# A change to a kernel

A Trainium2 kernel in raw Bass. Each change is traced through the code before it is run; then its result is given, and at the end why.

## The inputs

From the reference program:

~~~python
kernel_name = 'mk_xattn_ffn_d4_seqx_r8_16f22b'
~~~

The reference program's inputs, by name, type and shape:

~~~text
x: float32 [32, 128, 128]
ctx_1024: float32 [32, 128, 128]
mask_BxS2_ff1: float32 [32, 128]
mask_1x1xSxS2_bk0: bool [1, 1, 128, 128]
L0_xattn_Wq: float32 [128, 128]
L0_xattn_bq: float32 [128]
L0_xattn_Wk: float32 [128, 128]
L0_xattn_bk: float32 [128]
L0_xattn_Wv: float32 [128, 128]
L0_xattn_bv: float32 [128]
L0_xattn_Wo: float32 [128, 128]
L0_xattn_bo: float32 [128]
L0_ffn_gate_W: float32 [8, 128]
L0_ffn_expert_W: float32 [8, 128, 128]
L0_ffn_out_W: float32 [128, 128]
L1_xattn_wq: float32 [128, 128]
L1_xattn_wk: float32 [128, 128]
L1_xattn_wv: float32 [128, 128]
L1_xattn_ln_gamma: float32 [128]
L1_xattn_ln_beta: float32 [128]
L1_xattn_dense_w: float32 [128, 128]
L1_xattn_dense_b: float32 [128]
L1_ffn_Wg: float32 [8, 128]
L1_ffn_W1: float32 [8, 128, 512]
L1_ffn_b1: float32 [8, 512]
L1_ffn_W2: float32 [8, 512, 128]
L1_ffn_b2: float32 [8, 128]
L2_xattn_W_q: float32 [128, 128]
L2_xattn_b_q: float32 [128]
L2_xattn_W_k: float32 [128, 128]
L2_xattn_b_k: float32 [128]
L2_xattn_W_v: float32 [128, 128]
L2_xattn_b_v: float32 [128]
L2_xattn_W_o: float32 [128, 128]
L2_xattn_b_o: float32 [128]
L2_ffn_centroid: float32 [8, 128]
L2_ffn_Wg: float32 [8, 128, 342]
L2_ffn_bg: float32 [8, 342]
L2_ffn_W1: float32 [8, 128, 342]
L2_ffn_b1: float32 [8, 342]
L2_ffn_W2: float32 [8, 342, 128]
L2_ffn_b2: float32 [8, 128]
L3_xattn_Wq: float32 [1024, 128]
L3_xattn_bq: float32 [1024]
L3_xattn_Wk: float32 [1024, 128]
L3_xattn_bk: float32 [1024]
L3_xattn_Wv: float32 [1024, 128]
L3_xattn_bv: float32 [1024]
L3_xattn_Wo: float32 [128, 1024]
L3_xattn_bo: float32 [128]
L3_ffn_gate_w: float32 [8, 128]
L3_ffn_We: float32 [8, 128, 128]
~~~

## The kernel

This version passes the check below. Parts that the changes do not touch are left out, as marked.

~~~python
from contextlib import ExitStack
import concourse.bass as bass
from concourse import mybir
F32 = mybir.dt.float32
BF16 = mybir.dt.bfloat16
U8 = mybir.dt.uint8
I32 = mybir.dt.int32
ALU = mybir.AluOpType
ACT = mybir.ActivationFunctionType
AX = mybir.AxisListType
P = 128
B = 32
G = 4
NG = B // G
W = G * P
H = 16
DH = P // H
E = 8
# ... lines 19 to 27 left out
    def take(self, shape, dtype=F32):
        n = 1
        for s in shape:
            n *= s
        words = n if dtype == F32 else (n + 1) // 2
        words = (words + 15) // 16 * 16
        piece = self.tensor[:, self.at:self.at + words]
        self.at += words
        assert self.at <= self.words, self.at
        return self.shaped(piece, shape, n, dtype)
# ... lines 38 to 50 left out
def program(nc, t, out):
    ctx = ExitStack()
    with ctx:
# ... lines 54 to 58 left out
        mean = sb("mean", [P, B])
        var_eps = sb("var_eps", [P, B])
        rstd = sb("rstd", [P, B])
        ident = sb("ident", [P, P])
# ... lines 63 to 72 left out
        gates = {l: sb(f"gate{l}", [P, E]) for l in range(4)}
# ... lines 74 to 82 left out
        arena = Arena(sb("arena", [P, ARENA]), ARENA)
        pair = ctx.enter_context(nc.psum_tensor("pair", [P, 1024], F32))
        quad = ctx.enter_context(nc.psum_tensor("quad", [P, 2048], F32))
        single = [ctx.enter_context(nc.psum_tensor(f"single{i}", [P, 512], F32))[:] for i in range(2)]
        bank = [pair[:, 0:512], pair[:, 512:1024]] + [quad[:, 512 * i:512 * i + 512] for i in range(4)] + single
# ... lines 88 to 92 left out
        fw_in = {l: sem(f"fw_in{l}") for l in range(4)}
# ... lines 94 to 114 left out
        def mask_banks(pe, banks, masks):
            for r in range(2):
                rows = slice(64 * r, 64 * r + 64)
# ... lines 118 to 127 left out
        def load_sync(sp):
# ... lines 129 to 151 left out
            sp.dma_start(outw0[:], t["outw0"]).then_inc(fw_in[0], 16)
            sp.dma_start(gates[1][:], t["gate1"]).then_inc(fw_in[1], 16)
            sp.dma_start(wide[:, 0:4096], t["w1_1"]).then_inc(fw_in[1], 16)
            sp.dma_start(wide[:, 4096:8192], t["w2_1"]).then_inc(fw_in[1], 16)
            sp.dma_start(gates[2][:], t["gate2"]).then_inc(fw_in[0], 16)
            sp.dma_start(gates[3][:], t["gate3"]).then_inc(fw_in[3], 16)
            sp.dma_start(we3, t["we3"]).then_inc(fw_in[3], 16)
# ... lines 159 to 209 left out
        def rstd_of(pool, first):
            return pool.tensor_tensor(rstd[:, ds(first, G)], var_eps[:, ds(first, G)], neg_half[:], ALU.pow)
# ... lines 212 to 218 left out
        def first_rstd(pool, g):
            pool.wait_ge(setup_v, g + 1)
            rstd_of(pool, g * G).then_inc(setup_r, 1)
# ... lines 222 to 238 left out
        UNIT = 2 * G
        by_tile = nc.dram_tensor("tokens_by_expert", [E * REGION + E * P, ROW], F32).ap()
        done = nc.dram_tensor("outputs_by_choice", [2 * B * P, P], F32).ap()
# ... lines 242 to 249 left out
        d2, z2, key, sel1, sel2, sel, pos = (arena.hold([UNIT, E]) for _ in range(7))
# ... lines 251 to 336 left out
        def small_heads(l, phase):
# ... lines 338 to 350 left out
            ctxT = [arena.take([W]) for _ in range(2)]
            xn = [arena.take([G, P]) for _ in range(2)]
            xb = [arena.take([G, P]) for _ in range(2)]
            attnT = [arena.take([G, P]) for _ in range(2)]
            xnT = arena.take([W])
# ... lines 356 to 375 left out
            def load_ctx(sp, g):
                if g >= 2:
                    sp.wait_ge(s["v_mm"], g - 1)
                sp.dma_start(ctxT[g % 2], t["ctxT"][:, g * W:(g + 1) * W]).then_inc(s[f"ctx_in{g % 2}"], 16)
# ... lines 380 to 397 left out
            def tensor(pe):
                def turn_rows(g):
                    pe.wait_ge(s["xr_ready"], g + 1)
                    pe.wait_ge(s["k_evac"], min(g + 4, NG))
                    pe.wait_ge(s["x_done"], g + 1)
                    for j in range(G):
                        mm = pe.transpose(M[:, j * P:(j + 1) * P], xr[:, g * G + j, 0:P], ident[:])
                    mm.then_inc(s["rt_ready"], 1)
                def logits(g):
                    pe.wait_ge(s["rt_copied"], g + 1)
                    for j in range(G):
                        mm = pe.matmul(lg_part[:, j * E:(j + 1) * E], xrT[:, j * P:(j + 1) * P], gates[2][:],
                                       start=True, stop=True)
                    return mm
# ... lines 412 to 414 left out
                def turn(g):
                    pe.wait_ge(s["xn_ready"], g + 1)
                    if g >= 2:
                        pe.wait_ge(s["x_done"], g - 2)
                    elif g == 1:
                        pe.wait_ge(s["xnT_ready"], 1)
                    for j in range(G):
                        mm = pe.transpose(M[:, j * P:(j + 1) * P], xn[g % 2][:, j, :], ident[:])
                    mm.then_inc(s["tr_ready"], 1)
                def project_k(g, to):
                    pe.wait_ge(s[f"ctx_in{g % 2}"], 16 * (g // 2 + 1))
                    if g >= 2:
                        pe.wait_ge(s["xnT_ready"], g + 1)
                    pe.matmul(to, wk[:], ctxT[g % 2], start=True, stop=True).then_inc(s["k_ready"], 1)
                def project_q(g, to):
                    pe.wait_ge(s["xnT_ready"], g + 1)
# ... lines 431 to 434 left out
                    pe.matmul(to, wq[:], xnT, start=True, stop=True).then_inc(s["q_ready"], 1)
# ... lines 436 to 453 left out
                def scores(m, p):
# ... lines 455 to 458 left out
                    for r in range(2):
                        rows = strip(2 * p + r)
# ... lines 461 to 566 left out
            def scalar(act):
# ... lines 568 to 573 left out
                def evac_turn(g):
                    act.wait_ge(s["tr_ready"], g + 1)
                    if g >= 1:
                        act.wait_ge(s["q_ready"], g)
                    act.activation(xnT, M[:], ACT.Copy).then_inc(s["xnT_ready"], 1)
# ... lines 579 to 582 left out
                def evac_v(g, src):
# ... lines 584 to 586 left out
                    act.activation(diagonal(values[g % 2]),
                                   src.rearrange("p (c a e) -> p c a e", a=4, e=DH), ACT.Copy).then_inc(s["v_evac"], 1)
                def evac_rows(g):
                    act.wait_ge(s["rt_ready"], g + 1)
                    act.activation(xrT, M[:], ACT.Copy).then_inc(s["rt_copied"], 1)
                def turned_max(m):
                    act.wait_ge(s["mt_ready"], m + 1)
                    act.activation(mts[m % 2], O[:, 256:320].bitcast(BF16), ACT.Copy).then_inc(s["mts_ready"], 1)
# ... lines 595 to 597 left out
                act.activation(vcol, ident[:], ACT.Identity, bias=acol[l][:, 3:4], scale=0.0).then_inc(s["vcol_ready"], 1)
                if l == 2:
                    act.activation(cT2, gates[2][:], ACT.Square).then_inc(s["c_squared"], 1)
# ... lines 601 to 628 left out
            def vector(dve):
                def normed(g):
                    if l == 0:
                        dve.wait_ge(setup_r, g + 1)
                    if g >= 2:
                        dve.wait_ge(s["tr_ready"], g - 1)
                    for j in range(G):
                        n = g * G + j
                        mm = dve.tensor_scalar(xn[g % 2][:, j, :], x[:, n, :], mean[:, n:n + 1], rstd[:, n:n + 1],
                                               ALU.subtract, ALU.mult)
                    mm.then_inc(s["xn_ready"], 1)
# ... lines 640 to 643 left out
                def split_max(m):
# ... lines 645 to 649 left out
                    dve.scalar_tensor_tensor(out=lanes[:, :, 4:8], in0=wide_mx, scalar=-1.0, in1=lanes[:, :, 0:4],
                                             op0=ALU.mult, op1=ALU.subtract).then_inc(s["mhl_ready"], 1)
# ... lines 652 to 663 left out
                def route(k, slot):
# ... lines 665 to 671 left out
                    else:
                        find_rows(dve, k).then_inc(s["rows_ready"], 1)
                def rows_normal(g):
                    dve.wait_ge(s["rstd_ready"], g + 1)
# ... lines 676 to 752 left out
            def gpsimd(pool):
# ... lines 754 to 805 left out
                else:
                    for n in range(N):
# ... lines 808 to 816 left out
                        if j == 3 and g >= 1:
                            pool.wait_ge(s["stats_ready"], g)
                            rstd_of(pool, (g - 1) * G).then_inc(s["rstd_ready"], 1)
                        if n >= 16:
                            pool.wait_ge(s["rows_ready"], (n - 16) // UNIT + 1)
# ... lines 822 to 831 left out
        def rank_below(dve, logits, cmp, cmp2, rank, below, n=G):
# ... lines 833 to 847 left out
        def narrow(l, phase):
# ... lines 849 to 856 left out
            xn = [arena.take([G, P]) for _ in range(2)]
            xnT = arena.take([NG, W])
            logits, z, z2, ez, key, sel, sel2 = (arena.take([B, E]) for _ in range(7))
# ... lines 860 to 869 left out
            lg_bank = bank[7][:, 0:B * E]
# ... lines 871 to 881 left out
            def tensor(pe):
                def turn(g):
                    pe.wait_ge(s["xn_ready"], g + 1)
                    for j in range(G):
                        mm = pe.transpose(bank[g % 2][:, j * P:(j + 1) * P], xn[g % 2][:, j, :], ident[:])
                    mm.then_inc(s["tr_ready"], 1)
                def logits_of(g):
                    pe.wait_ge(s["xnT_ready"], g + 1)
# ... lines 890 to 893 left out
                    mm.then_inc(s["logits_ready"], 1)
                pe.wait_ge(fw_in[l], 16 * fw_loads[l])
# ... lines 896 to 924 left out
            def scalar(act):
                if l == 0:
                    act.wait_ge(s["fold_ready"], 1)
                    act.activation(folded.rearrange("p e m -> p (e m)"), bank[4][:, 0:2 * P], ACT.Copy).then_inc(s["folded"], 1)
                for g in range(NG):
                    act.wait_ge(s["tr_ready"], g + 1)
                    act.activation(xnT[:, g, :], bank[g % 2], ACT.Copy).then_inc(s["xnT_ready"], 1)
                act.wait_ge(s["logits_copied"], 1)
                act.activation(ez, z, ACT.Exp).then_inc(s["exp_ready"], 1)
# ... lines 934 to 947 left out
            def vector(dve):
                def normed(g):
                    if g >= 2:
                        dve.wait_ge(s["tr_ready"], g - 1)
                    for j in range(G):
                        n = g * G + j
                        mm = dve.tensor_scalar(xn[g % 2][:, j, :], x[:, n, :], mean[:, n:n + 1], rstd[:, n:n + 1],
                                               ALU.subtract, ALU.mult)
                    mm.then_inc(s["xn_ready"], 1)
# ... lines 957 to 986 left out
                dve.wait_ge(s["logits_ready"], NG)
# ... lines 988 to 995 left out
                dve.wait_ge(s["exp_ready"], 1)
# ... lines 997 to 1044 left out
            def gpsimd(pool):
                if l == 0:
                    for g in range(NG):
                        pool.wait_ge(s["stats_ready"], g + 1)
                        rstd_of(pool, g * G)
# ... lines 1050 to 1058 left out
                barrier(pool, phase)
            return sync, tensor, scalar, vector, gpsimd
        def linear_attention(phase):
            RING = 5
            s = twin_sems("pipelines", (
# ... lines 1064 to 1069 stand in the diff
            EPS_K = EPS_1 = 1e-6
            LOADS = 4 + 3 + 2 + 1
            arena.restart()
            ctxT = [arena.take([W]) for _ in range(2)]
            xn, xnT = arena.take([G, P]), arena.take([W])
            proj = [[arena.take([G, P]) for _ in range(3)] for _ in range(2)]
            v_wide = [arena.take([G, KW]) for _ in range(2)]
            qT = [arena.take([W]) for _ in range(2)]
            kvx = [arena.take([G, KW]) for _ in range(2)]
            att = [arena.take([G, P]) for _ in range(2)]
            attT = arena.take([W])
# ... lines 1081 to 1087 left out
            bnx, aggx = arena.take([G, 6]), arena.take([G, 2])
            gb, gcol = arena.take([3, P]), arena.take([2])
            em, em2 = arena.take([B]), arena.take([B])
            block_mask = arena.take([KW])
            w = arena.take([4, P])
# ... lines 1093 to 1100 stand in the diff
                here = 0 <= i < NG
# ... lines 1102 to 1115 stand in the diff
                    pe.wait_ge(ring_free[b], n)
                return ring[b]
            def ring_read(eng, key):
                b, _, serial = place[key]
                eng.wait_ge(s["ring_ready"], serial)
                return ring[b]
            def ring_copied(eng, key):
                b, n, _ = place[key]
                eng.wait_ge(ring_free[b], n + 1)
            def emptied(key):
                return ring_free[place[key][0]]
# ... lines 1127 to 1130 left out
            def sync(sp):
# ... lines 1132 to 1139 left out
                for g in range(NG):
                    if g >= 2:
                        sp.wait_ge(s["proj_ready"], 3 * (g - 1))
                    sp.dma_start(ctxT[g % 2], t["ctxT"][:, g * W:(g + 1) * W]).then_inc(s[f"ctx_in{g % 2}"], 16)
                barrier(sp, phase)
            def tensor(pe):
                def turn(g):
                    pe.wait_ge(s["xn_ready"], g + 1)
                    dst = ring_take(pe, ("turn", g))
                    for j in range(G):
                        mm = pe.transpose(dst[:, j * P:(j + 1) * P], xn[:, j, :], ident[:])
                    mm.then_inc(s["ring_ready"], 1)
                def project(g):
                    pe.wait_ge(s[f"ctx_in{g % 2}"], 16 * (g // 2 + 1))
                    for i, (n, dst, src) in enumerate(((1, K, ctxT[g % 2]), (2, V, ctxT[g % 2]), (0, Q, xnT))):
                        if n == 0:
                            ring_copied(pe, ("turn", g))
                        if g >= 1:
                            pe.wait_ge(s["proj_free"], 3 * (g - 1) + i + 1)
                        for j in range(G):
                            mm = pe.matmul(dst[:, j * P:(j + 1) * P], src[:, j * P:(j + 1) * P], w[:, n, :],
                                           start=True, stop=True)
                        mm.then_inc(s["proj_ready"], 1)
                def turn_q(g):
                    pe.wait_ge(s["proj_free"], 3 * g + 3)
                    dst = ring_take(pe, ("q", g))
                    for j in range(G):
                        mm = pe.transpose(dst[:, j * P:(j + 1) * P], proj[g % 2][0][:, j, :], ident[:])
                    mm.then_inc(s["ring_ready"], 1)
                def keys_values(g):
                    pe.wait_ge(s["k_final"], g + 1)
                    pe.wait_ge(s["v_ready"], g + 1)
                    for c in range(2):
                        dst = ring_take(pe, ("kv", g, c))
                        for a in range(2):
                            mm = pe.matmul(dst[:, a * KW:(a + 1) * KW], proj[g % 2][1][:, 2 * c + a, :],
                                           v_wide[g % 2][:, 2 * c + a, :], start=True, stop=True)
                        mm.then_inc(s["ring_ready"], 1)
                def attend(g):
                    pe.wait_ge(s["qT_ready"], g + 1)
                    pe.wait_ge(s["kv_masked"], g + 1)
                    for c in range(2):
                        dst = ring_take(pe, ("att", g, c))
                        for a in range(2):
                            j = 2 * c + a
                            mm = pe.matmul(dst[:, a * KW:(a + 1) * KW], qT[g % 2][:, j * P:(j + 1) * P],
                                           kvx[g % 2][:, j, :], start=True, stop=True)
                        mm.then_inc(s["ring_ready"], 1)
                def lift(g, j):
                    if j == 0:
                        pe.wait_ge(s["att_normed"], g + 1)
                    for c in range(2):
                        dst = ring_take(pe, ("swap", g, j, c))
                        for e in range(4):
                            mm = pe.transpose(dst[0:H, e * P:(e + 1) * P],
                                              att[g % 2][:, j, :].rearrange("p (h e) -> p h e", h=H)[:, :, 4 * c + e],
                                              ident[:])
                        mm.then_inc(s["ring_ready"], 1)
                def regroup(g):
                    dst = ring_take(pe, ("attT", g))
                    for j in range(G):
                        for c in range(2):
                            ring_copied(pe, ("swap", g, j, c))
                        pe.nop(nofuse=True)
                        for k in range(DH):
                            mm = pe.transpose(dst[:, j * P + k * H:j * P + (k + 1) * H], swap[0:H, j, k, :],
                                              ident[0:H, 0:H])
                    mm.then_inc(s["ring_ready"], 1)
                def output(g):
                    dst = ring_take(pe, ("y", g))
                    pe.matmul(dst, ones[0:1, :], gb[0:1, 2, :].unsqueeze(1).broadcast_to([1, G, P]),
                              start=True, stop=False, skip_group_check=True)
                    ring_copied(pe, ("attT", g))
                    for j in range(G):
# ... lines 1214 to 1221 stand in the diff
                        lift(i - 1, 0)
                    if 0 <= i + 1 < NG:
                        if i + 1 == 0:
                            pe.wait_ge(ww_in, 16 * LOADS)
# ... lines 1226 to 1231 stand in the diff
                    if 0 <= i < NG:
# ... lines 1233 to 1238 stand in the diff
                        regroup(i - 1)
                barrier(pe, phase)
            def scalar(act):
                def keep_turn(g):
                    src = ring_read(act, ("turn", g))
                    if g >= 1:
                        act.wait_ge(s["proj_ready"], 3 * (g - 1) + 3)
                    act.activation(xnT, src, ACT.Copy).then_inc(emptied(("turn", g)), 1)
                def normed(g):
                    act.wait_ge(s["rs_ready"], g + 1)
                    for i, src in ((1, K), (2, V), (0, Q)):
                        for j in range(G):
                            c = i * G + j
                            mm = act.activation(proj[g % 2][i][:, j, :], src[:, j * P:(j + 1) * P], ACT.Identity,
                                                bias=nm[g % 2][:, c:c + 1], scale=rs[g % 2][:, c:c + 1])
                        mm.then_inc(s["proj_free"], 1)
                def keep_q(g):
                    src = ring_read(act, ("q", g))
                    act.activation(qT[g % 2], src, ACT.Relu, bias=gcol[:, 1:2], scale=gcol[:, 0:1]
                                   ).then_inc(emptied(("q", g)), 1)
                def keep_swap(g, j, c):
                    src = ring_read(act, ("swap", g, j, c))
                    act.activation(swapped(j, c), src[0:H, :].rearrange("p (e n) -> p e n", e=4), ACT.Copy
                                   ).then_inc(emptied(("swap", g, j, c)), 1)
                def keep_attT(g):
                    src = ring_read(act, ("attT", g))
# ... lines 1265 to 1270 stand in the diff
                    for j in range(G):
                        mm = act.activation(y[g % 2][:, j, :], src[:, j * P:(j + 1) * P], ACT.Identity,
# ... lines 1273 to 1279 stand in the diff
                        for j, c in ((0, 0), (0, 1), (1, 0)):
# ... lines 1281 to 1286 stand in the diff
                    if 0 <= i + 1 < NG:
                        normed(i + 1)
                    if 0 <= i - 1 < NG:
# ... lines 1290 to 1295 stand in the diff
                    if g >= 1:
                        ring_read(dve, ("turn", g - 1))
                    for j in range(G):
                        n = g * G + j
                        mm = dve.tensor_scalar(xn[:, j, :], x[:, n, :], mean[:, n:n + 1], rstd[:, n:n + 1],
                                               ALU.subtract, ALU.mult)
                    mm.then_inc(s["xn_ready"], 1)
                def moments(g):
                    for serial, (i, src) in enumerate(((1, K), (2, V), (0, Q))):
                        dve.wait_ge(s["proj_ready"], 3 * g + serial + 1)
# ... lines 1306 to 1316 left out
                def finish_q(g):
                    ring_copied(dve, ("q", g))
                    dve.tensor_scalar(qT[g % 2], qT[g % 2], EPS_K, None, ALU.add).then_inc(s["qT_ready"], 1)
                def keep_swap(g, j, c):
                    src = ring_read(dve, ("swap", g, j, c))
                    dve.tensor_copy(swapped(j, c), src[0:H, :].rearrange("p (e n) -> p e n", e=4)
                                    ).then_inc(emptied(("swap", g, j, c)), 1)
                def mask_kv(g):
                    for c in range(2):
                        src = ring_read(dve, ("kv", g, c))
                        dve.tensor_tensor(kvx[g % 2][:, 2 * c:2 * c + 2, :],
                                          src[:, 0:2 * KW].rearrange("p (a k) -> p a k", a=2),
                                          block_mask.unsqueeze(1).broadcast_to([P, 2, KW]), ALU.mult
                                          ).then_inc(emptied(("kv", g, c)), 1)
                    dve.drain().then_inc(s["kv_masked"], 1)
                def normalise(g):
                    views = []
                    for c in range(2):
                        src = ring_read(dve, ("att", g, c))
# ... lines 1336 to 1340 left out
                    for c in range(2):
# ... lines 1342 to 1346 left out
                        mm.then_inc(emptied(("att", g, c)), 1)
                    dve.drain().then_inc(s["att_normed"], 1)
                def moments_y(g):
                    src = ring_read(dve, ("y", g))
# ... lines 1351 to 1356 left out
                    dve.tensor_scalar(vey[g % 2], aggy[g % 2][:, :, 1], EPS_1, None, ALU.add
                                      ).then_inc(s["yvar_ready"], 1)
                def residual(g):
                    dve.wait_ge(s["yg_ready"], g + 1)
                    dve.wait_ge(s["xb_ready"], g + 1)
# ... lines 1362 to 1367 stand in the diff
                        finish_k(i)
                    if 0 <= i + 1 < NG:
                        moments(i + 1)
                    if 1 <= i + 3 < NG:
                        normed(i + 3)
                    if 0 <= i < NG:
                        finish_q(i)
                    if 0 <= i - 1 < NG:
                        keep_swap(i - 1, 2, 1)
# ... lines 1377 to 1388 stand in the diff
                    pool.wait_ge(s["var_ready"], g + 1)
                    pool.tensor_tensor(rs[g % 2], ve[g % 2], half, ALU.pow)
                    pool.drain()
                    pool.tensor_tensor(nm[g % 2], agg[g % 2][:, :, 0], rs[g % 2], ALU.mult)
                    pool.drain()
                    pool.tensor_scalar(nm[g % 2], nm[g % 2], -1.0, None, ALU.mult).then_inc(s["rs_ready"], 1)
                def affine_k(g):
                    k = proj[g % 2][1]
                    pool.wait_ge(s["proj_free"], 3 * g + 1)
# ... lines 1398 to 1400 left out
                def affine_v(g):
                    v = proj[g % 2][2]
                    em_g, em2_g = (e[:, g * G:(g + 1) * G] for e in (em, em2))
                    pool.wait_ge(s["proj_free"], 3 * g + 2)
# ... lines 1405 to 1420 left out
                def affine_y(g):
                    ring_copied(pool, ("y", g))
# ... lines 1423 to 1442 left out
                for i in range(-2, NG + 3):
# ... lines 1444 to 1446 left out
                    if 0 <= i - 2 < NG:
                        scales_y(i - 2)
                    if 0 <= i + 1 < NG:
                        affine_v(i + 1)
                    if 0 <= i - 2 < NG:
# ... lines 1452 to 1465 stand in the diff
            K, F = 64, 512
# ... lines 1467 to 1473 stand in the diff
            work = arena.take([2, P])
            best = arena.take([2, E])
            sel, selT = arena.take([2, P]), arena.take([2, P])
            slot = arena.take([B, E])
            iota = arena.take([K])
# ... lines 1479 to 1488 left out
            lg_bank = bank[2][:, 0:B * E]
            w1 = wide[:, 0:E * F].rearrange("p (e f) -> p e f", e=E)
            w2 = wide[:, E * F:2 * E * F].rearrange("p (e b m) -> p e b m", e=E, b=FB)
            def sync(sp):
                sp.dma_start(b1c, t["b1_1"]).then_inc(fw_in[1], 16)
                for e in range(E):
                    row = t["b2_1"][e].rearrange("(a n) -> a n", a=1)
# ... lines 1496 to 1506 stand in the diff
                        if not first:
                            pe.wait_ge(s["x_done"], g)
                    if not (first and j == 0):
                        pe.wait_ge(s["ga_evac"], G * g + j)
                    pe.matmul(bank[0][:], xn[u][:, j, :], onehot[j % 2].rearrange("p e k -> p (e k)"),
                              start=True, stop=True).then_inc(s["ga_ready"], 1)
                    pe.wait_ge(s["pg_ready"], G * g + j + 1)
                    if not (first and j == 0):
                        pe.wait_ge(s["pt_evac"], G * g + j)
                    for k in range(E // 2):
                        mm = pe.transpose(bank[1][:, k * P:(k + 1) * P],
# ... lines 1518 to 1533 stand in the diff
                                      gate_of[:, 16 * k:16 * k + 16, :].rearrange("p b e -> p (b e)"), ident[:])
                mm.then_inc(s["gT_ready"], 1)
                pe.wait_ge(s["sel_ready"], 1)
                for k in range(2):
                    mm = pe.transpose(bank[5][:, k * P:(k + 1) * P], sel[:, k, :], ident[:])
                mm.then_inc(s["selT_ready"], 1)
                pe.wait_ge(s["selT_copied"], 1)
                pe.matmul(bank[6][:, 0:2 * P], upper, selT.rearrange("p a k -> p (a k)"),
# ... lines 1542 to 1544 left out
                def first(g, u, e):
                    for f in range(FB):
                        pe.wait_ge(s["h_evac"], (E * g + e) * FB + f + 1)
                        pe.matmul(bank[2 + f][:, 0:G * K], w1[:, e, f * P:(f + 1) * P], exT[u][:, e, :],
                                  start=True, stop=True).then_inc(s["h_ready"], 1)
                def second(g, pair, batches):
# ... lines 1551 to 1553 left out
                    for j in batches:
                        for f in range(FB):
                            for r in range(2):
                                e = 2 * pair + r
                                mm = pe.matmul(bank[6 + pair % 2][K * r:K * r + K, j * P:(j + 1) * P],
# ... lines 1559 to 1562 left out
                def group(g, u, last):
# ... lines 1564 to 1582 left out
                    for j in range(G):
                        for k in range(E // 2):
                            mm = pe.matmul(bank[0][:, j * P:(j + 1) * P], weightedT[u][:, j, k, :], out2[:, k, j, :],
                                           start=(k == 0), stop=(k == E // 2 - 1), skip_group_check=True)
                    mm.then_inc(s["y_ready"], 1)
# ... lines 1588 to 1596 stand in the diff
                def prep(g, u, j):
                    act.wait_ge(s["ga_ready"], G * g + j + 1)
                    act.activation(exT[u][:, :, j * K:(j + 1) * K], bank[0][:].rearrange("p (e k) -> p e k", e=E),
                                   ACT.Copy).then_inc(s["ga_evac"], 1)
                    act.wait_ge(s["pt_ready"], G * g + j + 1)
                    act.activation(weightedT[u][:, j, :, :].rearrange("p e k -> p (e k)"), bank[1][:],
                                   ACT.Copy).then_inc(s["pt_evac"], 1)
# ... lines 1604 to 1606 left out
                def group(g, u, last):
                    for e in range(E):
                        for f in range(FB):
                            n = (E * g + e) * FB + f
                            act.wait_ge(s["h_ready"], n + 1)
                            act.activation(h1T[e % 4][:, f, :], bank[2 + f][:, 0:G * K], ACT.Gelu_apprx_tanh,
# ... lines 1613 to 1618 left out
                loop(act, group)
                barrier(act, phase)
            def vector(dve):
                def normed(g, u, done):
                    for j in range(G):
# ... lines 1624 to 1634 stand in the diff
                    return col.unsqueeze(2).broadcast_to([P, B, E])
                dve.tensor_reduce(top, lg, AX.X, ALU.max)
                dve.drain()
                dve.tensor_tensor(lg, lg, bc(top), ALU.subtract).then_inc(s["shifted_ready"], 1)
                dve.wait_ge(s["exp_ready"], 1)
# ... lines 1640 to 1643 left out
                dve.tensor_tensor(gate_of, gate_of, bc(total), ALU.mult).then_inc(s["gates_ready"], 1)
                dve.wait_ge(s["gT_ready"], 1)
                dve.tensor_copy(work.rearrange("p a k -> p (a k)"), bank[4][:, 0:2 * P])
# ... lines 1647 to 1656 left out
                dve.tensor_copy(selT.rearrange("p a k -> p (a k)"), bank[5][:, 0:2 * P]).then_inc(s["selT_copied"], 1)
                dve.wait_ge(s["pos_ready"], 1)
                flat = slot.rearrange("p b e -> p (b e)")
                dve.tensor_tensor(flat, bank[6][:, 0:2 * P], selT.rearrange("p a k -> p (a k)"), ALU.mult)
# ... lines 1661 to 1672 left out
                normed(0, 0, s["xg_ready"])
# ... lines 1674 to 1697 left out
            def gpsimd(pool):
# ... lines 1699 to 1704 left out
                pool.drain().then_inc(fw_in[1], 16)
# ... lines 1706 to 1724 left out
        def gated_experts(phase):
# ... lines 1726 to 1759 left out
            lg_bank, count_bank = bank[2], bank[3][:, 0:2 * UNIT * E]
            cols_bank = bank[4][0:FR, 0:2 * FB * TILES]
            turn_bank, g_bank, u_bank, y_bank = bank[0:2], bank[2:4], bank[4:6], bank[6:8]
            def sync(sp):
                sp.dma_start(brow[0:E, :], t["bias_2"]).then_inc(fw_in[2], 16)
# ... lines 1765 to 1773 left out
                sp.wait_ge(s["shifted_ready"], 1)
            def tensor(pe):
                for g in range(2):
# ... lines 1777 to 1779 left out
                    mm.then_inc(s["tr_ready"], 1)
# ... lines 1781 to 1786 left out
                mm.then_inc(s["logits_ready"], 1)
                pe.wait_ge(s["sel_ready"], 1)
                count_chosen(pe, count_bank).then_inc(s["counts_ready"], 1)
                pe.wait_ge(fw_in[2], 16 * fw_loads[2])
# ... lines 1791 to 1795 left out
                def turn_tile(n):
# ... lines 1797 to 1799 left out
                    pe.transpose(turn_bank[n % 2][:, 0:P], tokens[:, n, 0:P], ident[:]).then_inc(s["turned"], 1)
# ... lines 1801 to 1815 left out
                def second(n, e):
                    if n >= 2:
                        pe.wait_ge(s["y_copied"], n - 1)
                    dst = y_bank[n % 2][:, 0:P]
# ... lines 1820 to 1834 left out
            def scalar(act):
                for g in range(2):
                    act.wait_ge(s["tr_ready"], g + 1)
                    act.activation(xrT[g], bank[g], ACT.Copy).then_inc(s["xrT_ready"], 1)
                act.wait_ge(fw_in[2], 16 * fw_loads[2])
# ... lines 1840 to 1843 left out
                def copy_weights(n):
# ... lines 1845 to 1847 left out
                    act.activation(wt[n % 2], wide[:, ds(e * STEP, 2 * F)], ACT.Copy).then_inc(s["w_ready"], 1)
# ... lines 1849 to 1860 left out
                act.wait_ge(s["shifted_ready"], 1)
                act.activation(gap, gap, ACT.Exp).then_inc(s["exp_ready"], 1)
            def vector(dve):
                for g in range(2):
                    normal_rows(dve, 2 * K + g).then_inc(s["xr_ready"], 1)
                dve.wait_ge(fw_in[2], 16 * fw_loads[2])
# ... lines 1867 to 1869 left out
                dve.wait_ge(s["logits_ready"], 1)
# ... lines 1871 to 1878 left out
                find_rows(dve, K).then_inc(s["rows_ready"], 1)
# ... lines 1880 to 1959 left out
                dve.drain().then_inc(s["shifted_ready"], 1)
                dve.wait_ge(s["exp_ready"], 1)
# ... lines 1962 to 1967 left out
            def gpsimd(pool):
# ... lines 1969 to 1975 left out
                pool.drain().then_inc(fw_in[2], 16)
                for n in range((K - 1) * UNIT, K * UNIT):
                    scatter(pool, n)
                pool.wait_ge(s["rows_ready"], 1)
# ... lines 1980 to 1993 left out
        def load_wide2(sp):
            F = 342
            by_expert = wide[:, 0:E * (2 * F + 3 * P)].rearrange("p (e f) -> p e f", e=E)
            sp.dma_start(by_expert[:, :, 0:2 * F], t["wgu_2"]).then_inc(fw_in[2], 16)
            sp.dma_start(by_expert[0:F // 3 + 1, :, 2 * F:], t["w2_2"]).then_inc(fw_in[2], 16)
        def wide_heads(phase):
            RING = 4
# ... lines 2001 to 2006 left out
            ring_ready = [s[f"ring_ready{b}"] for b in range(RING)]
# ... lines 2008 to 2018 left out
            ctxT = [arena.take([W]) for _ in range(2)]
            xb = [arena.take([G, P]) for _ in range(2)]
            attnT = [arena.take([HB, P]) for _ in range(2)]
            xn, xnT = arena.take([G, P]), arena.take([W])
# ... lines 2023 to 2061 left out
            def ring_take(pe, key):
                b, n = place[key]
                if n:
                    pe.wait_ge(ring_free[b], n)
                return ring[b]
            def ring_read(eng, key):
                b, n = place[key]
                eng.wait_ge(ring_ready[b], n + 1)
                return ring[b]
            def filled(key):
                return ring_ready[place[key][0]]
            def emptied(key):
                return ring_free[place[key][0]]
            def ring_copied(eng, key):
                b, n = place[key]
                eng.wait_ge(ring_free[b], n + 1)
            def load_results(sp, g):
                if g >= 2:
                    sp.wait_ge(gated["stats_ready"], g - 1)
                for i in range(2):
                    rows = slice((i * B + g * G) * P, (i * B + g * G + G) * P)
# ... lines 2083 to 2094 left out
            def rstd_results(pool, g):
                pool.wait_ge(gated["stats_ready"], g + 1)
                rstd_of(pool, g * G).then_inc(gated["rstd_ready"], 1)
            def sync(sp):
# ... lines 2099 to 2104 left out
                for g in range(NG):
# ... lines 2106 to 2108 left out
                    sp.dma_start(ctxT[g % 2], t["ctxT"][:, g * W:(g + 1) * W]).then_inc(s[f"ctx_in{g % 2}"], 16)
                barrier(sp, phase)
            def tensor(pe):
                def turn(g):
                    pe.wait_ge(s["xn_ready"], g + 1)
                    dst = ring_take(pe, ("turn", g))
                    for j in range(G):
                        mm = pe.transpose(dst[:, j * P:(j + 1) * P], xn[:, j, :], ident[:])
                    mm.then_inc(filled(("turn", g)), 1)
                def project(n, g, c):
                    dst = ring_take(pe, (n, g, c))
# ... lines 2120 to 2132 left out
                def scores(t):
# ... lines 2134 to 2140 left out
                    for i in range(4):
                        for r in range(2):
                            rows = slice(64 * r, 64 * r + 64)
# ... lines 2144 to 2148 left out
                def turn_probs(t):
                    for r in range(2):
                        dst = ring_take(pe, ("pt", t, r))
# ... lines 2152 to 2155 left out
                def attend(t):
# ... lines 2157 to 2161 left out
                    dst = ring_take(pe, ("o", t))
# ... lines 2163 to 2169 left out
                def output(n):
                    ring_copied(pe, ("o", 2 * n + 1))
                    dst = ring_take(pe, ("y", n))
# ... lines 2173 to 2179 left out
                dst = ring_take(pe, ("cvec", 0))
# ... lines 2181 to 2209 left out
            def scalar(act):
                def turned(g):
                    src = ring_read(act, ("turn", g))
                    act.activation(xnT, src, ACT.Copy).then_inc(emptied(("turn", g)), 1)
                def keep(n, g, c):
                    src = ring_read(act, (n, g, c))
                    if n == "q":
                        act.activation(qT[g % 2][:, c, :], src, ACT.Identity, bias=bcol[:, 3, c:c + 1],
                                       scale=SCALE).then_inc(emptied((n, g, c)), 1)
                    elif n == "v":
                        j, a = divmod(c, 2)
                        act.activation(values[g % 2][:, j, a * 512:(a + 1) * 512], src, ACT.Copy
                                       ).then_inc(emptied((n, g, c)), 1)
# ... lines 2223 to 2230 left out
                def copy_o(t):
                    src = ring_read(act, ("o", t))
                    act.activation(attnT[t // 2 % 2][:, 4 * (t % 2):4 * (t % 2) + 4, :].rearrange("p a q -> p (a q)"),
                                   src, ACT.Copy).then_inc(emptied(("o", t)), 1)
# ... lines 2235 to 2261 left out
            def vector(dve):
                def normed(g):
                    dve.wait_ge(gated["rstd_ready"], g + 1)
                    for j in range(G):
                        n = g * G + j
                        mm = dve.tensor_scalar(xn[:, j, :], x[:, n, :], mean[:, n:n + 1], rstd[:, n:n + 1],
                                               ALU.subtract, ALU.mult)
                    mm.then_inc(s["xn_ready"], 1)
                def keep(n, g, c):
                    src = ring_read(dve, (n, g, c))
                    if n == "k":
                        dve.tensor_scalar(kT[g % 2][:, c, :], src, bcol[:, 1, c:c + 1], None, ALU.add
                                          ).then_inc(emptied((n, g, c)), 1)
                    elif n == "v":
                        j, a = divmod(c, 2)
                        dve.tensor_copy(values[g % 2][:, j, a * 512:(a + 1) * 512], src
                                        ).then_inc(emptied((n, g, c)), 1)
# ... lines 2279 to 2285 left out
                def copy_pt(t, r):
                    src = ring_read(dve, ("pt", t, r))
                    dve.tensor_copy(probsT[t % 2][:, 4 * r:4 * r + 4, :].rearrange("p a q -> p (a q)"), src
                                    ).then_inc(emptied(("pt", t, r)), 1)
                def residual(n):
# ... lines 2291 to 2294 left out
                    mm.then_inc(emptied(("y", n)), 1)
# ... lines 2296 to 2315 left out
                dve.tensor_tensor(cvec, src[:, 0:P], bo, ALU.add).then_inc(emptied(("cvec", 0)), 1)
# ... lines 2317 to 2469 left out
~~~

## The check

Each version is built for the chip and then run in the instruction-level simulator with its race detector on. The run must end, and the outputs must be finite and agree with the reference within bounds. A version can fail by a data race, a semaphore race, a deadlock, NaN or inf, wrong values, a read of memory that it has not written, or a refusal by the build. The simulator fills memory that was never written with NaN and refuses most reads of bytes that still belong to an earlier tile.

## Change 1, to the kernel above

~~~diff
--- before.py
+++ after.py
@@ -1064,6 +1064,7 @@
                 "ctx_in0", "ctx_in1", "xn_ready", "proj_ready", "proj_free", "var_ready", "rs_ready", "kg_ready",
                 "k_final", "v_ready", "qT_ready", "kv_masked", "att_normed", "yvar_ready", "yrs_ready", "yn_ready",
                 "yg_ready", "xb_ready", "x_done", "stats_ready", "ring_ready", "masks_ready",
+                "rstd_ready", "rows_ready", "logits_ready",
                 "ring_free0", "ring_free1", "ring_free2", "ring_free3", "ring_free4"))
             ring_free = [s[f"ring_free{b}"] for b in range(RING)]
             KW = P + H
@@ -1093,8 +1094,11 @@
             half = arena.take([3 * G])
             ones = arena.take([P])
             swap = arena.take([G, DH, P])
+            rows = [arena.take([G, P]) for _ in range(2)]
             Q, K, V = bank[0:3]
+            lg_bank = V[:, 0:B * E]
             ring = bank[3:8]
+            gated_at = {NG - 1: (0, 1), NG: (2, 3), NG + 1: (4, 5), NG + 2: (6, 7)}
             def stages(i):
                 def swaps(j):
                     return (("swap", i - 1, j, 0), ("swap", i - 1, j, 1)) if 0 <= i - 1 < NG else ()
@@ -1102,14 +1106,16 @@
                 yield from (("q", i),) if here else ()
                 yield from swaps(0)
                 yield from (("turn", i + 2),) if 0 <= i + 2 < NG else ()
+                yield from (("rows", g) for g in gated_at.get(i, ()) if g < 5)
                 for j in (1, 2, 3):
                     yield from swaps(j)
                 yield from (("kv", i, 0), ("kv", i, 1)) if here else ()
                 yield from (("y", i - 2),) if 0 <= i - 2 < NG else ()
+                yield from (("rows", g) for g in gated_at.get(i, ()) if g >= 5)
                 yield from (("att", i, 0), ("att", i, 1)) if here else ()
                 yield from (("attT", i - 1),) if 0 <= i - 1 < NG else ()
             place = {key: (n % RING, n // RING, n + 1)
-                     for n, key in enumerate(key for i in range(-2, NG + 2) for key in stages(i))}
+                     for n, key in enumerate(key for i in range(-2, NG + 3) for key in stages(i))}
             def ring_take(pe, key):
                 b, n, _ = place[key]
                 if n:
@@ -1214,8 +1220,24 @@
                         mm = pe.matmul(dst[:, j * P:(j + 1) * P], attT[:, j * P:(j + 1) * P], w[:, 3, :],
                                        start=False, stop=True, skip_group_check=True)
                     mm.then_inc(s["ring_ready"], 1)
+                def turn_rows(g):
+                    pe.wait_ge(s["rows_ready"], g + 1)
+                    dst = ring_take(pe, ("rows", g))
+                    for j in range(G):
+                        mm = pe.transpose(dst[:, j * P:(j + 1) * P], rows[g % 2][:, j, :], ident[:])
+                    mm.then_inc(s["ring_ready"], 1)
+                def logits(g):
+                    if g == 0:
+                        pe.wait_ge(fw_in[1], 16 * 3)
+                        pe.wait_ge(s["proj_free"], 3 * NG)
+                    ring_copied(pe, ("rows", g))
+                    for j in range(G):
+                        n = g * G + j
+                        mm = pe.matmul(lg_bank[:, n * E:(n + 1) * E], ctxT[g % 2][:, j * P:(j + 1) * P], gates[1][:],
+                                       start=True, stop=True)
+                    mm.then_inc(s["logits_ready"], 1)
                 pe.wait_ge(s["masks_ready"], 1)
-                for i in range(-2, NG + 2):
+                for i in range(-2, NG + 3):
                     if 0 <= i < NG:
                         turn_q(i)
                     if 0 <= i - 1 < NG:
@@ -1226,6 +1248,9 @@
                         project(i + 1)
                     if 0 <= i + 2 < NG:
                         turn(i + 2)
+                    for g in gated_at.get(i, ()):
+                        if g < 5:
+                            turn_rows(g)
                     if 0 <= i - 1 < NG:
                         for j in (1, 2, 3):
                             lift(i - 1, j)
@@ -1233,6 +1258,11 @@
                         keys_values(i)
                     if 0 <= i - 2 < NG:
                         output(i - 2)
+                    for g in gated_at.get(i, ()):
+                        if g >= 5:
+                            turn_rows(g)
+                    for g in gated_at.get(i, ()):
+                        logits(g)
                     if 0 <= i < NG:
                         attend(i)
                     if 0 <= i - 1 < NG:
@@ -1265,6 +1295,13 @@
                     act.activation(attT.rearrange("p (j h k) -> p j k h", j=G, h=H),
                                    src.rearrange("p (j k h) -> p j k h", j=G, h=H), ACT.Copy
                                    ).then_inc(emptied(("attT", g)), 1)
+                def keep_rows(g):
+                    src = ring_read(act, ("rows", g))
+                    if g >= 2:
+                        act.wait_ge(s["logits_ready"], g - 1)
+                    else:
+                        act.wait_ge(s["proj_ready"], 3 * NG)
+                    act.activation(ctxT[g % 2], src, ACT.Copy).then_inc(emptied(("rows", g)), 1)
                 def normed_y(g):
                     act.wait_ge(s["yrs_ready"], g + 1)
                     src = ring_read(act, ("y", g))
@@ -1273,7 +1310,7 @@
                                             bias=nmy[g % 2][:, j:j + 1], scale=rsy[g % 2][:, j:j + 1])
                     mm.then_inc(emptied(("y", g)), 1)
                 act.wait_ge(ww_in, 16 * LOADS)
-                for i in range(-2, NG + 2):
+                for i in range(-2, NG + 3):
                     if 0 <= i < NG:
                         keep_q(i)
                     if 0 <= i - 1 < NG:
@@ -1281,6 +1318,9 @@
                             keep_swap(i - 1, j, c)
                     if 0 <= i + 2 < NG:
                         keep_turn(i + 2)
+                    for g in gated_at.get(i, ()):
+                        if g < 5:
+                            keep_rows(g)
                     if 0 <= i - 1 < NG:
                         for j, c in ((1, 1), (2, 0), (3, 0)):
                             keep_swap(i - 1, j, c)
@@ -1290,6 +1330,9 @@
                         keep_attT(i - 1)
                     if 0 <= i - 2 < NG:
                         normed_y(i - 2)
+                    for g in gated_at.get(i, ()):
+                        if g >= 5:
+                            keep_rows(g)
                 barrier(act, phase)
             def vector(dve):
                 def normed(g):
@@ -1362,6 +1405,16 @@
                     dve.tensor_tensor(x[:, g * G:(g + 1) * G, :], xb[g % 2], y[g % 2], ALU.add).then_inc(s["x_done"], 1)
                     dve.drain()
                     stats_of(dve, g * G, bnx, aggx).then_inc(s["stats_ready"], 1)
+                def normed_rows(g):
+                    dve.wait_ge(s["rstd_ready"], g + 1)
+                    if g >= 2:
+                        ring_read(dve, ("rows", g - 2))
+                    for j in range(G):
+                        n = g * G + j
+                        mm = dve.tensor_scalar(rows[g % 2][:, j, :], x[:, n, :], mean[:, n:n + 1], rstd[:, n:n + 1],
+                                               ALU.subtract, ALU.mult)
+                    mm.then_inc(s["rows_ready"], 1)
+                rows_at = {NG - 1: (0, 1), NG: (2, 3, 4)}
                 normed(0)
                 for i in range(-2, NG + 3):
                     if 0 <= i < NG:
@@ -1377,12 +1430,18 @@
                         keep_swap(i - 1, 3, 1)
                     if 0 <= i < NG:
                         mask_kv(i)
+                    for g in rows_at.get(i, ()):
+                        normed_rows(g)
                     if 0 <= i - 2 < NG:
                         moments_y(i - 2)
+                    if i == NG + 1:
+                        normed_rows(5)
                     if 0 <= i - 3 < NG:
                         residual(i - 3)
                     if 0 <= i < NG:
                         normalise(i)
+                normed_rows(6)
+                normed_rows(7)
                 barrier(dve, phase)
             def gpsimd(pool):
                 def scales(g):
@@ -1452,14 +1511,14 @@
                         affine_y(i - 2)
                     if 0 <= i - 3 < NG:
                         pool.wait_ge(s["stats_ready"], i - 2)
-                        rstd_of(pool, (i - 3) * G)
+                        rstd_of(pool, (i - 3) * G).then_inc(s["rstd_ready"], 1)
                     if 0 <= i - 1 < NG:
                         shifted(i - 1)
                 barrier(pool, phase)
             return sync, tensor, scalar, vector, gpsimd
         def expert_choice(phase):
             s = twin_sems("experts", (
-                "xn_ready", "tr_ready", "xnT_ready", "logits_ready", "shifted_ready", "exp_ready", "gates_ready",
+                "shifted_ready", "exp_ready", "gates_ready",
                 "gT_ready", "sel_ready", "selT_ready", "selT_copied", "pos_ready",
                 "xg_ready", "oh_ready", "pg_ready", "ga_ready", "ga_evac", "pt_ready", "pt_evac", "h_ready",
                 "h_evac", "w2_ready", "o2_evac", "y_ready", "x_done", "stats_ready"))
@@ -1467,7 +1526,6 @@
             FB = F // P
             arena.restart()
             xn = [arena.take([G, P]) for _ in range(2)]
-            xnT = [arena.take([W]) for _ in range(2)]
             lg = arena.take([B, E])
             gate_of = arena.take([B, E])
             top, total = arena.take([B]), arena.take([B])
@@ -1496,11 +1554,6 @@
                     sp.dma_start(b2p[K * (e % 2):K * (e % 2) + K, e // 2, :], row.broadcast_to([K, P])).then_inc(fw_in[1], 16)
                 barrier(sp, phase)
             def tensor(pe):
-                def turn(g):
-                    pe.wait_ge(s["xn_ready"], g + 1)
-                    for j in range(G):
-                        mm = pe.transpose(bank[g % 2][:, j * P:(j + 1) * P], xn[g % 2][:, j, :], ident[:])
-                    mm.then_inc(s["tr_ready"], 1)
                 def prep(g, u, j, first=False):
                     pe.wait_ge(s["oh_ready"], G * g + j + 1)
                     if j == 0:
@@ -1518,16 +1571,6 @@
                                           weighted[j % 2][:, 2 * k:2 * k + 2, :].rearrange("p e k -> p (e k)"), ident[:])
                     mm.then_inc(s["pt_ready"], 1)
                 pe.wait_ge(fw_in[1], 16 * fw_loads[1])
-                turn(0)
-                for g in range(NG):
-                    if g + 1 < NG:
-                        turn(g + 1)
-                    pe.wait_ge(s["xnT_ready"], g + 1)
-                    for j in range(G):
-                        n = g * G + j
-                        mm = pe.matmul(lg_bank[:, n * E:(n + 1) * E], xnT[g % 2][:, j * P:(j + 1) * P], gates[1][:],
-                                       start=True, stop=True)
-                    mm.then_inc(s["logits_ready"], 1)
                 pe.wait_ge(s["gates_ready"], 1)
                 for k in range(2):
                     mm = pe.transpose(bank[4][:, k * P:(k + 1) * P],
@@ -1588,9 +1631,6 @@
                 loop(pe, group)
                 barrier(pe, phase)
             def scalar(act):
-                for g in range(NG):
-                    act.wait_ge(s["tr_ready"], g + 1)
-                    act.activation(xnT[g % 2], bank[g % 2], ACT.Copy).then_inc(s["xnT_ready"], 1)
                 act.wait_ge(s["shifted_ready"], 1)
                 act.activation(gate_of.rearrange("p b e -> p (b e)"), lg.rearrange("p b e -> p (b e)"),
                                ACT.Exp).then_inc(s["exp_ready"], 1)
@@ -1624,11 +1664,6 @@
                         mm = dve.tensor_scalar(xn[u][:, j, :], x[:, ds(g * G + j, 1), :], mean[:, ds(g * G + j, 1)],
                                                rstd[:, ds(g * G + j, 1)], ALU.subtract, ALU.mult)
                     mm.then_inc(done, 1)
-                for g in range(NG):
-                    if g >= 2:
-                        dve.wait_ge(s["tr_ready"], g - 1)
-                    normed(g, g % 2, s["xn_ready"])
-                dve.wait_ge(s["logits_ready"], NG)
                 dve.tensor_copy(lg.rearrange("p b e -> p (b e)"), lg_bank)
                 dve.drain()
                 def bc(col):
~~~

### Trace

1. Hunks in diff order.
- Linear attention semaphores: adds `rstd_ready`, `rows_ready`, `logits_ready`.
- Arena: adds `rows`, two `[G, P]` F32 buffers. `lg_bank = V[:, 0:B * E]` is 256 columns of bank 2. `gated_at` is {7: (0,1), 8: (2,3), 9: (4,5), 10: (6,7)}.
- `stages`: rows with g < 5 come after the turn, rows with g >= 5 after y. `place` now runs to i = 10.
- Tensor: adds `turn_rows` and `logits`, with one more loop trip.
- Scalar: adds `keep_rows`, which writes `ctxT[g % 2]`.
- Vector: adds `normed_rows`; `rows_at` is {7: (0,1), 8: (2,3,4)}, rows 5 goes at i = 9, rows 6 and 7 after the loop.
- Pool: `rstd_of` now increments `rstd_ready`.
- `expert_choice`: drops four semaphores, `xnT`, and the turn, logits and normalising loops on three engines with their waits.

2. Does the order of ring takes match `place`? At i = 7 `stages` yields q(7), swaps (6,0,*), rows 0 and 1, swaps (6,1..3,*), kv(7), y(5), att(7), attT(6). The tensor queue takes `turn_q(7)`, `lift(6, 0)`, `turn_rows(0)`, `turn_rows(1)`, lifts 1 to 3, `keys_values(7)`, `output(5)`, logits (no take), `attend(7)`, `regroup(6)`. At i = 9 both give rows 4, y(7), rows 5; at i = 10 both give rows 6, 7. The orders agree.

3. Serial numbers near the first use. Trips -2 and -1 yield one key each, total 2. Trip 0 yields q, turn, two kv, two att: total 8. Trip 1 adds eight swaps and attT: 15, total 23. Trips 2 to 5 yield 16 each, with y: total 87. Trip 6 has no turn: 15, total 102. In trip 7: q(7) = 103, swap(6,0,0) = 104, swap(6,0,1) = 105, rows 0 = 106, rows 1 = 107, swap(6,1,0) = 108, swap(6,1,1) = 109, swap(6,2,0) = 110, swap(6,2,1) = 111. `ring_ready` is incremented only by the tensor queue, once per key, in this order.

4. Who feeds `turn_rows(0)`? It begins with `pe.wait_ge(s["rows_ready"], g + 1)`, so it needs the value 1. The only increment is `mm.then_inc(s["rows_ready"], 1)` in `normed_rows`. The first call is in `for g in rows_at.get(i, ()): normed_rows(g)` at vector trip 7; no earlier trip has an entry.

5. What stands ahead of that call on the vector queue in trip 7? The printed lines give `finish_k(7)`, no moments(8), no normed(10), `finish_q(7)`, then, since i - 1 = 6 < 8, `keep_swap(i - 1, 2, 1)` and `keep_swap(i - 1, 3, 1)`, then `mask_kv(7)`, and only then `normed_rows(0)`. `keep_swap(6, 2, 1)` opens with `ring_read`, that is `eng.wait_ge(s["ring_ready"], serial)` with serial 111.

6. Can the tensor queue bring `ring_ready` to 111 first? In trip 7 it issues `turn_q(7)` (103) and `lift(6, 0)` (104, 105). `project(8)` and `turn(9)` are skipped. Then the added loop over `gated_at[7]` calls `turn_rows(0)`, placed before `for j in (1, 2, 3): lift(i - 1, j)`. It waits for `rows_ready` >= 1. Transposes for swap(6,2,1) are issued only afterwards, by `lift(6, 2)`. While the wait holds, `ring_ready` stays at 105.

7. Is there any way out? The vector queue needs 111 while the count is held at 105; the tensor queue needs `rows_ready` 1 while the vector queue is held before the only instruction that raises it. Each engine has its own instruction stream and queue, and PSUM work on the tensor side completes in program order; the Trainium skill's PSUM page allows only weight loads to be pulled ahead of running matmuls, which does not carry a later `lift` past a semaphore wait. Another engine cannot help: `ring_ready` is raised by the tensor queue alone and `rows_ready` by the vector queue alone. Semaphores that started above zero would be needed, and nothing printed gives that. The cycle is closed and does not depend on timing.

8. What does the scalar queue do then? At trip 7 it takes `keep_swap(6,0,0)` and `(6,0,1)`, then waits for swap(6,1,0), serial 108, ahead of `keep_rows(0)`. It stops too, as a consequence. Pool then also has no further `var_ready` or `stats_ready` input beyond what was already issued, and the barrier is never met.

9. Is the same crossing repeated? At trip 8 `turn_rows(2)` waits for `rows_ready` 3, while the vector queue must first pass `keep_swap(7, 2, 1)`, produced by `lift(7, 2)` behind `turn_rows(2)`. It has the same shape but is never reached.

10. Would `lg_bank` collide with V? `logits(0)` waits `proj_free` >= 24, which the scalar engine raises only after its last read of K, V and Q for group 7. Those reads follow `rs_ready`, which pool raises after `var_ready`, and the vector side's `moments(7)` waits on `proj_ready` for its reads of these banks; the tail of `moments`, where `var_ready` would be raised, is left out. Each matmul is `start=True, stop=True` on disjoint columns, so cleared bits do no harm.

11. Would `ctxT` be overwritten too early? `keep_rows(0)` and `(1)` wait `proj_ready` >= 24, so all projections have read it; from g = 2 the wait is `logits_ready` >= g - 1, covering logits of g - 2. The last context DMA landed before `project(7)` ran, through `ctx_in`. Closed by these waits.

12. Does `fw_in[1]` >= 48 fit? The printed early increments are gate1, w1_1 and w2_1, 16 each; `b1c` and the rest come in the next phase, after the barrier. Some lines of `load_sync` are left out, so nothing further is claimed.

13. Removed waits in `expert_choice`: `logits_ready` = 8 before the copy of `lg_bank` goes, leaving the phase barrier to order it. The body of `barrier` is left out. The space for `rows` is 1024 words per partition; `ARENA` is left out, so no total can be formed.

14. Weighing. The crossing in steps 4 to 7 is met in trip 7 on every schedule, before any logits, and needs no unseen line. The open items of steps 12 and 13 are possible at most; a build refusal for space would come earlier, but nothing printed supports it. The forecast is a deadlock: the tensor queue held in `turn_rows(0)` on `rows_ready`, the vector queue held in `keep_swap(6, 2, 1)` on `ring_ready`.

Verdict before the run: it deadlocks (chance of passing: 3 in 100).

### Result

The version deadlocked.

~~~text
DeadlockException: Deadlock detected!
simulate(): machine quiescent with 11 timeline(s) still parked — deadlock:
  Core 0: DVE waits for ACT, ACT waits for PE, PE waits for DVE.
  The program has branches, so an instruction said to be still to come may never run.
  Core 0: DVE is stuck at I-23030 (TensorCopy, kernel.py:1365): pipelines_20 (Sem188) is 105 and must be >= 111. ACT I-20404 (Activation, kernel.py:2252) would add 1, but comes 1134 instructions after I-17880, where ACT is stuck; 136 more instructions would add to it.
  Core 0: ACT is stuck at I-17880 (Activation, kernel.py:1291): pipelines_20 (Sem188) is 105 and must be >= 108. PE I-5626 (Matmult, kernel.py:1227) would add 1, but comes 4 instructions after I-5622, where PE is stuck; 136 more instructions would add to it.
  Core 0: PE is stuck at I-5622 (EventSemaphore, just before kernel.py:1227): pipelines_23 (Sem191) is 0 and must be >= 1. DVE I-23042 (TensorScalarPtr, kernel.py:1414) would add 1, but comes 8 instructions after I-23030, whe
~~~

## Trying a fix

Steps 4 to 7 found it: PE parks in `turn_rows(0)`, `rows_ready` 0 of 1; DVE in `keep_swap(6, 2, 1)`, `ring_ready` 105 of 111; ACT's 108 follows. Step 9 names the twin. `normed_rows` must precede the swap copies; moving it on DVE leaves `place` unchanged.

~~~diff
--- before.py
+++ after.py
@@ -1426,4 +1426,6 @@
                     if 0 <= i < NG:
                         finish_q(i)
+                    for g in rows_at.get(i, ()):
+                        normed_rows(g)
                     if 0 <= i - 1 < NG:
                         keep_swap(i - 1, 2, 1)
@@ -1431,6 +1433,4 @@
                     if 0 <= i < NG:
                         mask_kv(i)
-                    for g in rows_at.get(i, ()):
-                        normed_rows(g)
                     if 0 <= i - 2 < NG:
                         moments_y(i - 2)
~~~

Rows 0 and 1 now need only `rstd_ready` 1 and 2, from earlier trips. At trip 8, rows 4 needs `rstd_ready` 5, fed by `residual(4)` in trip 7, and `turn_rows(2)`, which follows rows 2. Rows 5 to 7 wait only on earlier work. Ring order and arena are unchanged. Hidden risks are the `fw_in[1]` count and the barrier now ordering `lg_bank`; a pass is likely. Chance of passing: 86 in 100.

The patched version passed the check.

The pass confirms the new order with row 4 moved as well, and that neither `fw_in[1]` nor the barrier hid a fault that the check finds; the patched version was not run on a chip. It cures the fault, but the swap copies now stand behind the `rstd_ready` waits. "must precede the swap copies" is too strong: `turn_rows` could instead move behind the lifts and `keys_values`, with `stages` and `keep_rows` moved alike, which was not run.

## Why change 1 failed

The deciding rule comes from the code: two in-order queues each wait for an increment that stands behind the other's wait. Before the change the turns and logits ran in `expert_choice`, after the phase barrier, so no row work stood between the swaps. A chip would hang too, since the Trainium skill's architecture page says engines synchronise only through semaphores, and its hang page lists unsatisfiable waits.

The trace in hindsight. The forecast of a deadlock was right. Steps 4 to 6 decided it, and the message bears out the serials counted in step 3; step 8's wait on the scalar queue is confirmed as well. Where steps 3 and 7 say that the tensor queue alone raises `ring_ready`, that holds within this phase only: the message lists a later ACT increment of the same semaphore, which stands 1134 instructions behind the point where ACT is stuck and so cannot open the cycle. That is why the message leads from DVE through ACT to PE. Step 9's second crossing, at trip 8, was not reached by the failing run; the patched version removes it too, because rows 2, 3 and 4 also move ahead of the swaps. Steps 12 and 13 left doubts resting on left-out lines (`load_sync`, `barrier`, `ARENA`). The failing run had been built, so space was no obstacle, and the patched version passes with the same `fw_in[1]` wait and without the removed `logits_ready` wait. Step 10 left the tail of `moments` open; the pass shows no fault there.

To carry over. When new work is threaded into several in-order engine queues, check for each new wait that its increment does not stand, on the producing queue, behind a wait that depends, directly or through other queues, on something the waiting queue issues later. A matching ring order between takes and `place` does not show this.
